# A change to a kernel

A Trainium2 kernel in Tile. Each change is traced through the code before it is run; then its result is given, and at the end why.

## The inputs

From the reference program:

~~~python
kernel_name = 'mk_perceiver_d1_seqx_r2_819b60'
~~~

The reference program's inputs, by name, type and shape:

~~~text
x: float32 [4, 128, 2048]
pos_BxS: int32 [4, 128]
ctx_1024: float32 [4, 2048, 512]
L0_xattn_attn_read_w: float32 [512, 3, 4]
L0_xattn_attn_read_g: float32 [1536]
L0_xattn_attn_read_b: float32 [1536]
L0_xattn_qkv_w: float32 [3, 512, 512]
L0_xattn_attn_wod_w: float32 [520, 512]
L0_xattn_attn_wab_w: float32 [112, 512]
L0_xattn_attn_wab_b: float32 [112]
L0_xattn_attn_du_w: float32 [512, 8]
L0_xattn_attn_du_b: float32 [512]
L0_xattn_mlp_read_w: float32 [512, 2, 4]
L0_xattn_mlp_read_g: float32 [1024]
L0_xattn_mlp_read_b: float32 [1024]
L0_xattn_mlp_wod_w: float32 [520, 2048]
L0_xattn_mlp_wab_w: float32 [112, 2048]
L0_xattn_mlp_wab_b: float32 [112]
L0_xattn_mlp_du_w: float32 [512, 8]
L0_xattn_mlp_du_b: float32 [512]
L0_attn_scales_q: float32 [16, 4096]
L0_attn_scales_k: float32 [16, 1024]
L0_attn_scales_v: float32 [16, 1024]
L0_attn_scales_o: float32 [32, 2048]
L0_attn_qw_q: int32 [2048, 4096]
L0_attn_qw_k: int32 [2048, 1024]
L0_attn_qw_v: int32 [2048, 1024]
L0_attn_qw_o: int32 [4096, 2048]
L0_ffn_base_w: float32 [2048, 2048]
L0_ffn_base_b: float32 [2048]
L0_ffn_A: float32 [64, 2048]
L0_ffn_B: float32 [16, 2048, 64]
L0_ffn_router_w: float32 [16, 2048]
~~~

## The kernel

This version passes the check below. Parts that the changes do not touch are left out, as marked.

~~~python
import math
from contextlib import ExitStack
import numpy as np
import concourse.bass as bass
import concourse.tile as tile
from concourse import mybir
# ... lines 7 to 12 stand in the diff
AX = mybir.AxisListType
P = 128
B, S = 4, 128
T = B * S
D = 2048
C = 4
H = D // C
HT = H // P
KT = D // P
NR = 120
# ... lines 23 to 28 stand in the diff
TWO_PI_3 = float(np.float32(2 * math.pi - TWO_PI_1 - 0.0019340515136718750))
MAGIC = 12582912.0
PI_IN = float(np.nextafter(np.float32(math.pi), np.float32(0)))
MASKED = -1e30
@with_exitstack
def tile_kernel(ctx: ExitStack, tc: tile.TileContext, io: dict):
    nc = tc.nc
# ... lines 36 to 45 stand in the diff
        return psum.tile([P, T], F32, tag="s", name="ps_s", bufs=2)
    def ps_t():
        return psum.tile([P, T], F32, tag="t", name="ps_t", bufs=2)
    def ps_o():
        return psum.tile([P, T], F32, tag="o", name="ps_o", bufs=1)
    def wt():
        return work.tile([P, T], F32, tag="w", name="w", bufs=6)
    def over(ap, n):
        return ap.unsqueeze(1).to_broadcast([ap.shape[0], n, ap.shape[1]])
    def heads(ap):
        return ap.rearrange("p (h k) -> p h k", k=P)
    def chunk(src, shape, dt=F32):
        n = math.prod(shape)
        t = wch.tile([P, D], dt, tag="wch", name="wch")
        nc.sync.dma_start(out=t[:, :n], in_=src)
        if len(shape) == 1:
            return t[:, :n]
        return t[:, :n].rearrange("p (a b) -> p a b", b=shape[-1])
    def param(name, shape):
        t = const.tile(shape, F32, tag=name, name=name)
# ... lines 66 to 72 stand in the diff
    make_identity(nc, ident)
    causal = const.tile([P, P], F32, tag="causal", name="causal")
    make_causal_mask(nc, causal, MASKED)
    ones_d = const.tile([P, P], F32, tag="ones_d", name="ones_d")
    nc.gpsimd.memset(ones_d, 1.0 / D)
    ones_h = const.tile([P, P], F32, tag="ones_h", name="ones_h")
    nc.gpsimd.memset(ones_h, 1.0 / H)
    rope_c = param("rope_c", [P, 4])
    w_rd_a = param("w_rd_a", [P, HT * 12])
    g_rd_a = param("g_rd_a", [P, 12])
    b_rd_a = param("b_rd_a", [P, 12])
    w_rd_m = param("w_rd_m", [P, HT * 8])
    g_rd_m = param("g_rd_m", [P, 8])
    b_rd_m = param("b_rd_m", [P, 8])
    base_b = param("base_b", [P, KT])
    def layernorm(src, dst, n, ones, gb=None):
        mu = ps_s()
        for k in range(n):
            nc.tensor.matmul(mu, ones, src[:, k, :], start=(k == 0), stop=(k == n - 1))
        var = ps_s()
        for g in range(0, n, 4):
            nc.vector.tensor_tensor(dst[:, g : g + 4, :], src[:, g : g + 4, :], over(mu, 4), ALU.subtract)
            for k in range(g, g + 4):
                sq = wt()
                nc.scalar.activation(sq, dst[:, k, :], AF.Square)
                nc.tensor.matmul(var, ones, sq, start=(k == 0), stop=(k == n - 1))
        rs = wt()
        nc.vector.tensor_scalar_add(rs, var, 1e-5)
        nc.scalar.activation(rs, rs, AF.Sqrt)
        rstd = wt()
        nc.vector.reciprocal(rstd, rs)
        for g in range(0, n, 4):
            nc.vector.tensor_tensor(dst[:, g : g + 4, :], dst[:, g : g + 4, :], over(rstd, 4), ALU.mult)
        if gb is not None:
            for k in range(n):
                nc.scalar.activation(
                    dst[:, k, :], dst[:, k, :], AF.Identity,
                    scale=gb[0][:, k : k + 1], bias=gb[1][:, k : k + 1],
                )
    def sin_cos(pool, ang, n, sign, name):
        out = []
        for phase in (0.25, 0.0):
            k = pool.tile([P, n], F32, tag="sc_k", name="sc_k")
            nc.vector.tensor_scalar(k, ang, 1.0 / (2 * math.pi), phase, ALU.mult, ALU.add)
# ... lines 117 to 119 left out
            nc.vector.scalar_tensor_tensor(r, k, -TWO_PI_1, ang, ALU.mult, ALU.add)
            nc.vector.scalar_tensor_tensor(r, k, -TWO_PI_2, r, ALU.mult, ALU.add)
            nc.vector.scalar_tensor_tensor(r, k, -TWO_PI_3, r, ALU.mult, ALU.add)
            if phase:
                nc.vector.tensor_scalar_add(r, r, math.pi / 2)
# ... lines 125 to 127 left out
            out.append(t)
        nc.vector.tensor_scalar(out[1], out[1], sign, None, ALU.mult)
        return out
    def softmax_t(sc, scale):
        s = work.tile([P, T], F32, tag="sm_s", name="sm_s")
        nc.vector.scalar_tensor_tensor(heads(s), heads(sc), scale, over(causal, 4), ALU.mult, ALU.add)
        nm = small.tile([P, 4], F32, tag="nm", name="nm")
        nc.vector.tensor_reduce(nm, heads(s), AX.X, ALU.max, negate=True)
        den = small.tile([P, 4], F32, tag="den", name="den")
        for h in range(4):
            nc.scalar.activation(
                s[:, h * P : (h + 1) * P], s[:, h * P : (h + 1) * P], AF.Exp,
                bias=nm[:, h : h + 1], accum_out=den[:, h : h + 1],
            )
        rd = small.tile([P, 4], F32, tag="rd", name="rd")
        nc.vector.reciprocal(rd, den)
        nc.vector.tensor_tensor(
            heads(s), heads(s), rd.unsqueeze(2).to_broadcast([P, 4, P]), ALU.mult
        )
        return s
    def transpose_4(s):
        tp = ps_t()
        for h in range(4):
            nc.tensor.transpose(tp[:, h * P : (h + 1) * P], s[:, h * P : (h + 1) * P], ident)
        pt = work.tile([P, T], F32, tag="sm_t", name="sm_t")
        nc.scalar.copy(pt, tp)
        return pt
    layernorm(R, N, KT, ones_d)
    def rat_read(y, o, w_rd, n_out, gb):
        for t in range(HT):
            for c in range(C):
                w = w_rd[:, t * 4 * n_out + o * 4 + c : t * 4 * n_out + o * 4 + c + 1]
                if c == 0:
                    nc.scalar.activation(y[:, t, :], N[:, t, :], AF.Copy, scale=w)
                else:
                    nc.vector.scalar_tensor_tensor(
                        y[:, t, :], N[:, 4 * c + t, :], w, y[:, t, :], ALU.mult, ALU.add
                    )
        layernorm(y, y, HT, ones_h, gb)
    def softplus(pool, out, x, n):
        e = pool.tile([P, T], F32, tag="sp_e", name="sp_e")[:n]
        nc.scalar.activation(e, x, AF.Abs)
        nc.scalar.activation(e, e, AF.Exp, scale=-1.0)
        u = pool.tile([P, T], F32, tag="sp_u", name="sp_u")[:n]
        nc.vector.tensor_scalar_add(u, e, 1.0)
        nc.vector.scalar_tensor_tensor(e, u, -1.0, e, ALU.add, ALU.subtract)
        nc.scalar.activation(u, u, AF.Ln)
        nc.vector.tensor_sub(u, u, e)
        nc.vector.scalar_tensor_tensor(out, x, 0.0, u, ALU.max, ALU.add)
    def rat_write(pool, y, nk, wod, wcat, name):
        ab_b = pool.tile([NR, 1], F32, tag="ab_b", name="ab_b")
        nc.vector.memset(ab_b, 0.0)
        nc.sync.dma_start(out=ab_b[8:NR, :], in_=io[f"wab_b_{name}"])
        du_w = pool.tile([8, H], F32, tag="du_w", name="du_w")
        nc.sync.dma_start(out=du_w, in_=io[f"du_w_{name}"])
        du_b = pool.tile([P, HT], F32, tag="du_b", name="du_b")
        nc.sync.dma_start(out=du_b, in_=io[f"du_b_{name}"])
        sel = pool.tile([NR, 7 * P], F32, tag="sel", name="sel")
        nc.sync.dma_start(out=sel, in_=io["sel"])
        pc = ps_mm()[:NR]
# ... lines 188 to 190 left out
        nc.scalar.activation(ab, pc, AF.Identity, bias=ab_b)
# ... lines 192 to 196 left out
        for c in range(3):
            cs = slice(c * T, (c + 1) * T)
            pa = ps_s()
            nc.tensor.matmul(pa, sel[:, c * P : (c + 1) * P], sp, start=True, stop=True)
            nc.scalar.mul(a_neg[:, cs], pa, -1.0)
            den = wt()
            nc.vector.tensor_scalar_add(den, a_neg[:, cs], -1e-5)
            rec = wt()
            nc.vector.reciprocal(rec, den)
            pb = ps_t()
            nc.tensor.matmul(pb, sel[:, (3 + c) * P : (4 + c) * P], ab, start=True, stop=True)
            nc.vector.tensor_mul(gain[:, cs], pb, rec)
        pk = ps_o()
        nc.tensor.matmul(pk, sel[:, 6 * P : 7 * P], ab, start=True, stop=True)
        nc.scalar.copy(skip, pk)
# ... lines 212 to 214 left out
        for t in range(HT):
            w = wod(t)
            po = ps_mm()
            for k in range(nk):
                nc.tensor.matmul(po, w[:, k, :], y[:, k, :], start=(k == 0), stop=(k == nk - 1))
            out = wt()
            nc.scalar.copy(out, po)
            pd = ps_s()
            nc.tensor.matmul(pd, du_w[:, t * P : (t + 1) * P], ab[0:8, :], start=True, stop=True)
            xd = wt()
            nc.scalar.activation(xd, pd, AF.Identity, bias=du_b[:, t : t + 1])
            delta = wt()
            softplus(pool, delta, xd, P)
            abar = pool.tile([P, 3 * T], F32, tag="abar", name="abar", bufs=2)
            nc.vector.tensor_tensor(by_c(abar), by_c(a_neg), over(delta, 3), ALU.mult)
            nc.scalar.activation(abar, abar, AF.Exp)
            e1 = pool.tile([P, 3 * T], F32, tag="e1", name="e1")
            nc.vector.scalar_tensor_tensor(e1, abar, -1.0, gain, ALU.add, ALU.mult)
            nc.vector.tensor_tensor(by_c(e1), by_c(e1), over(out, 3), ALU.mult)
            nc.gpsimd.tensor_tensor(n4[:, 0:3, t, :], n4[:, 0:3, t, :], by_c(abar), ALU.mult)
            nc.vector.tensor_tensor(n4[:, 0:3, t, :], n4[:, 0:3, t, :], by_c(e1), ALU.add)
            s1 = pool.tile([P, T], F32, tag="s1", name="s1", bufs=2)
            nc.gpsimd.tensor_tensor(s1, delta, skip, ALU.mult)
            nc.gpsimd.tensor_tensor(s1, s1, out, ALU.mult)
            nc.gpsimd.tensor_tensor(n4[:, 3, t, :], n4[:, 3, t, :], s1, ALU.add)
    with tc.tile_pool(name="mix", bufs=1) as mix:
        oT = mix.tile([P, HT, T], F32, tag="oT", name="oT")
        with tc.tile_pool(name="xa", bufs=1) as xa:
            perm = xa.tile([P, P], F32, tag="perm", name="perm")
            nc.sync.dma_start(out=perm, in_=io["perm"])
            posi = xa.tile([P, T], I32, tag="posi", name="posi")
            nc.sync.dma_start(out=posi, in_=io["pos"].to_broadcast([P, T]))
            ang = xa.tile([P, T], F32, tag="ang", name="ang")
            nc.vector.tensor_copy(ang, posi)
            nc.vector.tensor_scalar(ang, ang, rope_c[:, 0:1], None, ALU.mult)
            cos1, sin1 = sin_cos(xa, ang, T, rope_c[:, 1:2], "r1_")
            idx = xa.tile([P, S], I32, tag="idx", name="idx")
            nc.gpsimd.iota(idx, [[1, S]], base=0, channel_multiplier=0)
            ang2 = xa.tile([P, S], F32, tag="ang2", name="ang2")
            nc.vector.tensor_copy(ang2, idx)
            nc.vector.tensor_scalar(ang2, ang2, rope_c[:, 2:3], None, ALU.mult)
            cos2, sin2 = sin_cos(xa, ang2, S, rope_c[:, 3:4], "r2_")
            qT = xa.tile([P, HT, T], F32, tag="qT", name="qT")
            kbd = [xa.tile([P, B, 4, P], F32, tag=f"kbd{j}", name=f"kbd{j}") for j in range(HT)]
            for j in range(HT):
                nc.gpsimd.memset(kbd[j], 0.0)
            vsb = xa.tile([P, B, H], F32, tag="vsb", name="vsb")
            for o in range(3):
                y = xa.tile([P, HT, T], F32, tag="y", name="y", bufs=2)
                rat_read(y, o, w_rd_a, 3, (g_rd_a[:, 4 * o : 4 * o + 4], b_rd_a[:, 4 * o : 4 * o + 4]))
                w = chunk(io["w_qkv"][o], [HT, H])
                if o == 2:
                    for b in range(B):
                        pv = ps_mm()
                        for k in range(HT):
                            nc.tensor.matmul(
                                pv, y[:, k, b * S : (b + 1) * S], w[:, k, :],
                                start=(k == 0), stop=(k == HT - 1),
                            )
                        nc.scalar.copy(vsb[:, b, :], pv)
                    continue
                for j in range(HT):
                    pq = ps_mm()
                    for k in range(HT):
                        nc.tensor.matmul(
                            pq, w[:, k, j * P : (j + 1) * P], y[:, k, :],
                            start=(k == 0), stop=(k == HT - 1),
                        )
                    raw = wt()
                    nc.scalar.copy(raw, pq)
                    sw = ps_t()
                    nc.tensor.matmul(sw, perm, raw, start=True, stop=True)
                    a = wt()
                    nc.vector.tensor_mul(a, raw, cos1)
                    bb = wt()
                    nc.vector.tensor_mul(bb, sw, sin1)
                    if o == 0:
                        nc.vector.tensor_add(qT[:, j, :], a, bb)
                    else:
                        for h in range(4):
                            r = slice(32 * h, 32 * h + 32)
                            nc.vector.tensor_add(
                                kbd[j][r, :, h, :],
                                a[r].rearrange("p (b s) -> p b s", s=S),
                                bb[r].rearrange("p (b s) -> p b s", s=S),
                            )
            def scores_1(b, j):
                sc = ps_s()
                nc.tensor.matmul(
                    sc, qT[:, j, b * S : (b + 1) * S],
                    kbd[j][:, b].rearrange("p h k -> p (h k)"), start=True, stop=True,
                )
                return b, j, softmax_t(sc, 1.0 / math.sqrt(32.0))
            def values_1(b, j, s):
                pt = transpose_4(s)
                po = ps_o()
                for h in range(4):
                    nc.tensor.matmul(
                        po[32 * h : 32 * h + 32, 0:S],
                        vsb[:, b, j * P + 32 * h : j * P + 32 * h + 32],
                        pt[:, h * P : (h + 1) * P], start=True, stop=True,
                    )
                nc.vector.tensor_copy(oT[:, j, b * S : (b + 1) * S], po[:, 0:S])
            todo = None
            for b in range(B):
                for j in range(HT):
                    nxt = scores_1(b, j)
                    if todo is not None:
# ... lines 323 to 325 left out
        with tc.tile_pool(name="rw", bufs=1) as rw:
            wcat = rw.tile([P, HT, NR], F32, tag="wcat_a", name="wcat_a")
            nc.sync.dma_start(out=wcat, in_=io["w_cat_a"])
            wod_a = chunk(io["w_od_a"], [HT, H])
            rat_write(rw, oT, HT, lambda t: wod_a[:, :, t * P : (t + 1) * P], wcat, "a")
    with tc.tile_pool(name="mlp", bufs=1) as mlp:
        mT = mlp.tile([P, MT, T], F32, tag="mT", name="mT")
        with tc.tile_pool(name="mrd", bufs=1) as mrd:
            ys = []
            for o in range(2):
                y = mrd.tile([P, HT, T], F32, tag=f"y{o}", name=f"y{o}")
                rat_read(y, o, w_rd_m, 2, (g_rd_m[:, 4 * o : 4 * o + 4], b_rd_m[:, 4 * o : 4 * o + 4]))
                ys.append(y)
            for mg in range(MT // 4):
                w2 = [chunk(io["w_ctx"][o, mg], [HT, 4 * P]) for o in range(2)]
                for m in range(4):
                    pg = []
                    for o in range(2):
                        pm = ps_mm()
                        for k in range(HT):
                            nc.tensor.matmul(
                                pm, w2[o][:, k, m * P : (m + 1) * P], ys[o][:, k, :],
                                start=(k == 0), stop=(k == HT - 1),
                            )
                        pg.append(pm)
                    sg = wt()
                    nc.scalar.activation(sg, pg[0], AF.Sigmoid)
                    nc.vector.tensor_mul(sg, pg[0], sg)
                    nc.vector.tensor_mul(mT[:, 4 * mg + m, :], pg[1], sg)
        with tc.tile_pool(name="rw2", bufs=1) as rw:
            wcat = rw.tile([P, MT, NR], F32, tag="wcat_m", name="wcat_m")
            nc.sync.dma_start(out=wcat, in_=io["w_cat_m"])
# ... lines 358 to 536 stand in the diff
                    ALU.mult,
# ... lines 538 to 562 stand in the diff
    def feats(w, axis):
        w = np.moveaxis(w, axis, 0)
        w = w.reshape((HT, P, C) + w.shape[1:])
        return np.moveaxis(np.moveaxis(w, 2, 0), (0, 1, 2), (axis, axis + 1, axis + 2))
    def rows(w):
        return w.reshape(-1, P, w.shape[1]).transpose(1, 0, 2)
    x = a["x"].reshape(T, D)
    n["x"] = ca(feats(x, 1).transpose(3, 1, 2, 0).reshape(P, KT, T))
    n["pos"] = ca(a["pos_BxS"].reshape(1, T))
    p = np.arange(P)
    half = np.float32(16)
    inv1 = (np.float32(1) / np.float32(10000) ** (np.arange(16, dtype=np.float32) / half)).astype(np.float32)
    inv2 = (np.float32(1) / np.float32(10000) ** (np.arange(0, 128, 2, dtype=np.float32) / np.float32(128))).astype(np.float32)
    n["rope_c"] = ca(
        np.stack([inv1[p % 16], np.where(p % 32 < 16, -1, 1), inv2[p % 64], np.where(p < 64, -1, 1)], 1).astype(np.float32)
    )
    n["perm"] = (p[:, None] == (p[None, :] ^ 16)).astype(np.float32)
    sel = np.zeros((NR, 7, P), np.float32)
    for c in range(3):
        sel[8 + (p % 16) * 3 + c, c, p] = 1
        sel[56 + (p % 16) * 3 + c, 3 + c, p] = 1
    sel[104 + p % 16, 6, p] = 1
    n["sel"] = sel.reshape(NR, 7 * P)
    for s, k, o in (("a", "attn", 3), ("m", "mlp", 2)):
        f = lambda name: a[f"L0_xattn_{k}_{name}"]
        n[f"w_rd_{s}"] = ca(f("read_w").reshape(HT, P, o * C).transpose(1, 0, 2).reshape(P, -1))
        n[f"g_rd_{s}"] = ca(f("read_g").reshape(o * HT, P).T)
        n[f"b_rd_{s}"] = ca(f("read_b").reshape(o * HT, P).T)
        n[f"w_cat_{s}"] = ca(rows(np.concatenate([f("wod_w")[H:], f("wab_w")], 0).T))
        n[f"wab_b_{s}"] = ca(f("wab_b").reshape(-1, 1))
        n[f"du_w_{s}"] = ca(f("du_w").T)
        n[f"du_b_{s}"] = ca(f("du_b").reshape(HT, P).T)
    n["w_od_a"] = ca(rows(a["L0_xattn_attn_wod_w"][:H].T).reshape(P, -1))
    w = rows(a["L0_xattn_mlp_wod_w"][:H].T).reshape(P, MT, HT, P)
    n["w_od_m"] = ca(w.transpose(2, 0, 1, 3).reshape(HT, P, -1))
# ... lines 598 to 619 stand in the diff
    from concourse.bass_utils import run_bass_kernel_spmd
    arrays = _layout({k: np.asarray(v) for k, v in inputs.items()})
    nc = bacc.Bacc("TRN2", target_bir_lowering=False, num_devices=1)
    io = {
        k: nc.dram_tensor(f"in_{k}", v.shape, mybir.dt.from_np(v.dtype), kind="ExternalInput").ap()
        for k, v in arrays.items()
    }
    io["out"] = nc.dram_tensor("out_0", (KT, P, T), F32, kind="ExternalOutput").ap()
    with tile.TileContext(nc) as tc:
        tile_kernel(tc, io)
    r = run_bass_kernel_spmd(nc, [{f"in_{k}": v for k, v in arrays.items()}], core_ids=[0])
    out = np.asarray(r.results[0]["out_0"]).reshape(C, HT, P, T)
    return np.ascontiguousarray(out.transpose(3, 1, 2, 0)).reshape(B, S, D)
~~~

## The check

Each version is built for the chip and then run in the instruction-level simulator with its race detector on. The run must end, and the outputs must be finite and agree with the reference within bounds. A version can fail by a data race, a semaphore race, a deadlock, NaN or inf, wrong values, a read of memory that it has not written, or a refusal by the build. The simulator fills memory that was never written with NaN and refuses most reads of bytes that still belong to an earlier tile. Tile gives a tile its slot at its first write; tiles of one tag take their slots in the order in which the code first writes them, while other ready work may be reordered; a deadlock over slots is found when the kernel is built.

## Change 1, to the kernel above

~~~diff
--- before.py
+++ after.py
@@ -7,6 +7,7 @@
 from concourse.masks import make_causal_mask, make_identity
 from concourse._compat import with_exitstack
 F32 = mybir.dt.float32
+F32R = mybir.dt.float32r
 I32 = mybir.dt.int32
 AF = mybir.ActivationFunctionType
 ALU = mybir.AluOpType
@@ -23,6 +24,9 @@
 MT = 16
 NH, NKV = 32, 8
 HEADS = NH // NKV
+NU = NH + 2 * NKV
+NP = 6
+OUT_P = (1, 4, 6)
 E, RK = 16, 64
 TWO_PI_1 = 6.28125
 TWO_PI_2 = float(np.float32(0.0019340515136718750))
@@ -36,10 +40,12 @@
     PSUM = bass.MemoryType.PSUM
     const = ctx.enter_context(tc.tile_pool(name="const", bufs=1))
     big = ctx.enter_context(tc.tile_pool(name="big", bufs=1))
-    wch = ctx.enter_context(tc.tile_pool(name="wch", bufs=3))
-    work = ctx.enter_context(tc.tile_pool(name="work", bufs=2))
-    small = ctx.enter_context(tc.tile_pool(name="small", bufs=4))
-    psum = ctx.enter_context(tc.tile_pool(name="psum", bufs=2, space=PSUM))
+    first = ExitStack()
+    hid = first.enter_context(tc.tile_pool(name="hid", bufs=1))
+    wch = first.enter_context(tc.tile_pool(name="wch", bufs=3))
+    work = first.enter_context(tc.tile_pool(name="work", bufs=2))
+    small = first.enter_context(tc.tile_pool(name="small", bufs=4))
+    psum = first.enter_context(tc.tile_pool(name="psum", bufs=2, space=PSUM))
     def ps_mm():
         return psum.tile([P, T], F32, tag="mm", name="ps_mm", bufs=3)
     def ps_s():
@@ -66,7 +72,7 @@
         nc.sync.dma_start(out=t, in_=io[name])
         return t
     R = big.tile([P, KT, T], F32, tag="R", name="R")
-    N = big.tile([P, KT, T], F32, tag="N", name="N")
+    N = hid.tile([P, KT, T], F32, tag="N", name="N")
     for c in range(C):
         nc.sync.dma_start(out=R[:, 4 * c : 4 * c + 4, :], in_=io["x"][:, 4 * c : 4 * c + 4, :])
     ident = const.tile([P, P], F32, tag="ident", name="ident")
@@ -358,179 +364,285 @@
             rat_write(rw, mT, MT, lambda t: chunk(io["w_od_m"][t], [MT, P]), wcat, "m")
     for g in range(0, KT, 4):
         nc.vector.tensor_add(R[:, g : g + 4, :], R[:, g : g + 4, :], N[:, g : g + 4, :])
-    layernorm(R, N, KT, ones_d)
-    with tc.tile_pool(name="ga", bufs=2) as ga:
-        oT2 = ga.tile([P, NH // 2, T], F32, tag="oT2", name="oT2", bufs=1)
-        def project(w_name, s_name, head):
-            wi = chunk(io[w_name][head], [4, T], I32)
-            sc = ga.tile([P, HT, P], F32, tag="sc", name="sc")
-            for pb in range(4):
-                nc.sync.dma_start(
-                    out=sc[32 * pb : 32 * pb + 32],
-                    in_=io[s_name][head, pb : pb + 1].to_broadcast([32, HT, P]),
+    first.close()
+    norm = ctx.enter_context(tc.tile_pool(name="norm", bufs=1))
+    tiny = ctx.enter_context(tc.tile_pool(name="tiny", bufs=4))
+    ps = ctx.enter_context(tc.tile_pool(name="ps", bufs=1, space=PSUM))
+    Nh = norm.tile([P, KT, T], F32R, tag="Nh", name="Nh")
+    Nl = norm.tile([P, KT, T], F32R, tag="Nl", name="Nl")
+    def ps_u():
+        return ps.tile([P, T], F32, tag="u", name="ps_u", bufs=5)
+    def ps_a():
+        return ps.tile([P, T], F32, tag="a", name="ps_a", bufs=3)
+    def split(hi, lo, x):
+        nc.scalar.copy(hi, x)
+        nc.vector.tensor_tensor(lo, x, hi.bitcast(F32), ALU.subtract)
+    def norm_split(pool, grouped):
+        for b in range(B):
+            bs = slice(b * S, (b + 1) * S)
+            stats = tiny.tile([P, HT, 6], F32, tag="stats", name="stats")
+            tok = []
+            for t in range(HT):
+                tp = ps_u()
+                for c in range(C):
+                    nc.tensor.transpose(tp[:, c * P : (c + 1) * P], R[:, 4 * c + t, bs], ident)
+                nc.vector.bn_stats(stats[:, t, :], tp)
+                tok.append(tp)
+            mv = tiny.tile([P, 2], F32, tag="mv", name="mv")
+            nc.vector.bn_aggr(mv, stats.rearrange("p t s -> p (t s)"))
+            rs = tiny.tile([P, 1], F32, tag="rs", name="rs")
+            nc.vector.tensor_scalar_add(rs, mv[:, 1:2], 1e-5)
+            nc.scalar.activation(rs, rs, AF.Sqrt)
+            nc.vector.reciprocal(rs, rs)
+            nm = tiny.tile([P, 1], F32, tag="nmr", name="nmr")
+            nc.vector.scalar_tensor_tensor(nm, mv[:, 0:1], -1.0, rs, ALU.mult, ALU.mult)
+            z = pool.tile([P, HT, C, P], F32, tag="z_tok", name="z_tok", bufs=2)
+            for t in range(HT):
+                nc.scalar.activation(
+                    z[:, t].rearrange("p c k -> p (c k)"), tok[t], AF.Identity, scale=rs, bias=nm
                 )
-            pq = ps_mm()
-            for half in range(2):
-                wf = ga.tile([P, 2, T], F32, tag="wf", name="wf", bufs=3)
-                nc.vector.scalar_tensor_tensor(
-                    wf, wi[:, 2 * half : 2 * half + 2, :], -8.0,
-                    over(sc.rearrange("p t m -> p (t m)"), 2), ALU.add, ALU.mult,
+            for q in range(HT):
+                tp = ps_a()
+                for i in range(4):
+                    src = z[:, q, :, 32 * i : 32 * i + 32] if grouped else z[:, i, q, :]
+                    nc.tensor.transpose(tp[:, i * P : (i + 1) * P], src, ident)
+                split(Nh[:, 4 * q : 4 * q + 4, bs], Nl[:, 4 * q : 4 * q + 4, bs], heads(tp))
+    with tc.tile_pool(name="ga", bufs=1) as ga:
+        s_h = ga.tile([P, NU * KT], F32, tag="s_h", name="s_h")
+        nc.sync.dma_start(out=s_h, in_=io["s_h"])
+        s_o = ga.tile([P, NH * KT], F32, tag="s_o", name="s_o")
+        nc.sync.dma_start(out=s_o, in_=io["s_o"])
+        ident_r = ga.tile([P, P], F32R, tag="ident_r", name="ident_r")
+        nc.vector.tensor_copy(ident_r, ident)
+        causal_r = ga.tile([P, B, P], F32R, tag="causal_r", name="causal_r")
+        nc.vector.tensor_copy(causal_r, over(causal, B))
+        with tc.tile_pool(name="ln2", bufs=1) as ln2:
+            norm_split(ln2, True)
+        def weights(src, lo, n):
+            wi = ga.tile([P, 6 * P], I32, tag="wi", name="wi", bufs=4)
+            nc.sync.dma_start(out=wi[:, : n * P], in_=src[:, lo * P : (lo + n) * P])
+            w = ga.tile([P, 6 * P], F32R, tag="wq", name="wq", bufs=6)
+            nc.scalar.activation(w[:, : n * P], wi[:, : n * P], AF.Copy, bias=-8.0)
+            return [w[:, i * P : (i + 1) * P] for i in range(n)]
+        def product(w, hi, lo):
+            pm = ps_u()
+            nc.tensor.matmul(pm, w, hi, start=True, stop=False)
+            nc.tensor.matmul(pm, w, lo, start=False, stop=True)
+            return pm
+        def tmp(tag, bufs):
+            return ga.tile([P, T], F32, tag=tag, name=tag, bufs=bufs)
+        def add_d(acc, pm, s):
+            nc.vector.scalar_tensor_tensor(acc, pm, s, acc, ALU.mult, ALU.add)
+        def add_p(acc, pm, s):
+            t = tmp("scaled", 4)
+            nc.scalar.activation(t, pm, AF.Copy, scale=s)
+            nc.gpsimd.tensor_tensor(acc, acc, t, ALU.add)
+        accs = {}
+        def head_p(u):
+            w = weights(io["w_h"][u], 0, NP)
+            acc = accs[u] = tmp("acc", 3)
+            def unit(g):
+                pm = product(w[g], Nh[:, g, :], Nl[:, g, :])
+                s = s_h[:, u * KT + g : u * KT + g + 1]
+                if g == 0:
+                    nc.scalar.activation(acc, pm, AF.Copy, scale=s)
+                else:
+                    add_p(acc, pm, s)
+            return [lambda g=g: unit(g) for g in range(NP)]
+        def head_d(u):
+            nd = (KT - NP) // 2
+            w = weights(io["w_h"][u], NP, nd) + weights(io["w_h"][u], NP + nd, nd)
+            acc = accs[u]
+            def unit(g):
+                pm = product(w[g - NP], Nh[:, g, :], Nl[:, g, :])
+                add_d(acc, pm, s_h[:, u * KT + g : u * KT + g + 1])
+            return [lambda g=g: unit(g) for g in range(NP, KT)]
+        def rope_2(acc, tag, bufs):
+            sw = tmp("swap", 2)
+            nc.sync.dma_start(out=sw[0:64], in_=acc[64:128])
+            nc.sync.dma_start(out=sw[64:128], in_=acc[0:64])
+            a = tmp(tag, bufs)
+            nc.vector.tensor_tensor(heads(a), heads(acc), over(cos2, B), ALU.mult)
+            nc.vector.tensor_tensor(heads(sw), heads(sw), over(sin2, B), ALU.mult)
+            nc.vector.tensor_add(a, a, sw)
+            return a
+        keys, vals, queries, outs = {}, {}, {}, {}
+        def head_end(u):
+            g, i = divmod(u, 2 + HEADS)
+            acc = accs.pop(u)
+            if i == 0:
+                keys[g] = rope_2(acc, "kT", 2)
+            elif i == 1:
+                tp = ps_a()
+                for b in range(B):
+                    nc.tensor.transpose(tp[:, b * P : (b + 1) * P], acc[:, b * S : (b + 1) * S], ident)
+                vals[g] = tmp("v", 2)
+                nc.scalar.copy(vals[g], tp)
+            else:
+                queries[HEADS * g + i - 2] = rope_2(acc, "qT", 3)
+        probs = {}
+        def scores_2(h):
+            sc = ps_a()
+            q, k = queries.pop(h), keys[h // HEADS]
+            nc.tensor.matmul(sc, ident_r, causal_r.rearrange("p b k -> p (b k)"), start=True, stop=False)
+            for b in range(B):
+                bs = slice(b * S, (b + 1) * S)
+                nc.tensor.matmul(sc[:, bs], q[:, bs], k[:, bs], start=False, stop=(b == B - 1))
+            nm = tiny.tile([P, B], F32, tag="nm2", name="nm2")
+            nc.vector.tensor_reduce(nm, heads(sc), AX.X, ALU.max, negate=True)
+            nc.vector.tensor_scalar(nm, nm, 1.0 / math.sqrt(128.0), None, ALU.mult)
+            s = tmp("soft", 2)
+            den = tiny.tile([P, B], F32, tag="den2", name="den2")
+            for b in range(B):
+                bs = slice(b * S, (b + 1) * S)
+                nc.scalar.activation(
+                    s[:, bs], sc[:, bs], AF.Exp, scale=1.0 / math.sqrt(128.0),
+                    bias=nm[:, b : b + 1], accum_out=den[:, b : b + 1],
                 )
-                for c in range(2):
-                    for t in range(HT):
-                        k = (2 * half + c) * HT + t
-                        nc.tensor.matmul(
-                            pq, wf[:, c, t * P : (t + 1) * P], N[:, k, :],
-                            start=(k == 0), stop=(k == KT - 1),
-                        )
-            return pq
-        def rope_2(pq, tag, bufs):
-            sw = wt()
-            nc.scalar.copy(sw[0:64], pq[64:128])
-            nc.scalar.copy(sw[64:128], pq[0:64])
-            a = wt()
-            nc.vector.tensor_tensor(heads(a), heads(pq), over(cos2, B), ALU.mult)
-            nc.vector.tensor_tensor(heads(sw), heads(sw), over(sin2, B), ALU.mult)
-            q = ga.tile([P, T], F32, tag=tag, name=tag, bufs=bufs)
-            nc.vector.tensor_add(q, a, sw)
-            return q
-        def group_steps(g, got):
-            def key():
-                got["k"] = rope_2(project("w_k", "s_k", g), "kT", 2)
-            def value():
-                pv = project("w_v", "s_v", g)
-                vt = wt()
-                nc.scalar.copy(vt, pv)
-                tp = ps_t()
-                for b in range(B):
-                    nc.tensor.transpose(tp[:, b * P : (b + 1) * P], vt[:, b * S : (b + 1) * S], ident)
-                v = ga.tile([P, T], F32, tag="v", name="v")
-                nc.scalar.copy(v, tp)
-                got["v"] = v
-            def query(i):
-                got["q"].append(rope_2(project("w_q", "s_q", g * HEADS + i), "qT2", 2 * HEADS))
-            got["q"] = []
-            return [key, value] + [lambda i=i: query(i) for i in range(HEADS)]
-        def attend(g, got):
-            state = {}
-            def scores(b):
+            rd = tiny.tile([P, B], F32, tag="rd2", name="rd2")
+            nc.vector.reciprocal(rd, den)
+            nc.vector.tensor_tensor(heads(s), heads(s), rd.unsqueeze(2).to_broadcast([P, B, P]), ALU.mult)
+            probs[h] = s
+        def values_2(h):
+            s, v = probs.pop(h), vals[h // HEADS]
+            tp = ps_a()
+            for b in range(B):
                 bs = slice(b * S, (b + 1) * S)
-                sc = ps_s()
-                for h in range(HEADS):
-                    nc.tensor.matmul(
-                        sc[:, h * P : (h + 1) * P], got["q"][h][:, bs], got["k"][:, bs],
-                        start=True, stop=True,
-                    )
-                state[b] = softmax_t(sc, 1.0 / math.sqrt(128.0))
-            def values(b):
-                pt = transpose_4(state.pop(b))
-                po = ps_o()
-                nc.tensor.matmul(po, got["v"][:, b * P : (b + 1) * P], pt, start=True, stop=True)
-                h0 = (g % (NKV // 2)) * HEADS
-                nc.vector.tensor_copy(oT2[:, h0 : h0 + HEADS, b * S : (b + 1) * S], heads(po))
-            def step(i):
-                if i > 0:
-                    values(i - 1)
-                if i < B:
-                    scores(i)
-            return [lambda i=i: step(i) for i in range(B + 1)]
-        def output_half(hh):
-            for m in range(KT):
-                wi = chunk(io["w_o"][hh, m], [D], I32)
-                pm = ps_mm()
-                for q in range(2):
-                    so = ga.tile([P, D // 2], F32, tag="so", name="so")
-                    nc.sync.dma_start(
-                        out=so, in_=io["s_o"][hh, m, q : q + 1].to_broadcast([P, D // 2])
-                    )
-                    wf = ga.tile([P, D // 2], F32, tag="wf", name="wf", bufs=3)
-                    nc.vector.scalar_tensor_tensor(
-                        wf, wi[:, q * (D // 2) : (q + 1) * (D // 2)], -8.0, so, ALU.add, ALU.mult
-                    )
-                    for i in range(8):
-                        k = 8 * q + i
-                        nc.tensor.matmul(
-                            pm, wf[:, i * P : (i + 1) * P], oT2[:, k, :],
-                            start=(k == 0), stop=(k == NH // 2 - 1),
-                        )
-                nc.vector.tensor_add(R[:, m, :], pm, R[:, m, :])
-        before = {}
-        for step in group_steps(0, before):
-            step()
-        for g in range(NKV):
-            after = {}
-            steps = attend(g, before)
-            ahead = group_steps(g + 1, after) if g + 1 < NKV else []
-            for i in range(max(len(steps), len(ahead))):
-                if i < len(ahead):
-                    ahead[i]()
-                if i < len(steps):
-                    steps[i]()
-            if g % (NKV // 2) == NKV // 2 - 1:
-                output_half(g // (NKV // 2))
-            before = after
-    layernorm(R, N, KT, ones_d)
+                nc.tensor.transpose(tp[:, bs], s[:, bs], ident)
+            pt = tmp("softT", 2)
+            nc.scalar.copy(pt, tp)
+            po = ps_a()
+            for b in range(B):
+                bs = slice(b * S, (b + 1) * S)
+                nc.tensor.matmul(po[:, bs], v[:, bs], pt[:, bs], start=True, stop=True)
+            oh = ga.tile([P, T], F32R, tag="oh", name="oh", bufs=3)
+            ol = ga.tile([P, T], F32R, tag="ol", name="ol", bufs=3)
+            split(oh, ol, po)
+            outs[h] = (oh, ol)
+        loaded = {}
+        def out_unit(h, m):
+            if m not in loaded.setdefault(h, {}):
+                n = min(6, KT - m)
+                for i, w in enumerate(weights(io["w_o"][h], m, n)):
+                    loaded[h][m + i] = w
+            hi, lo = outs[h]
+            pm = product(loaded[h][m], hi, lo)
+            s = s_o[:, h * KT + m : h * KT + m + 1]
+            (add_p if m % 8 in OUT_P else add_d)(R[:, m, :], pm, s)
+        def spread(*lists):
+            keyed = [((i + 0.5) / len(l), n, f) for n, l in enumerate(lists) for i, f in enumerate(l)]
+            return [f for _, _, f in sorted(keyed, key=lambda k: k[:2])]
+        pending = []
+        attend = []
+        last = NU + 2
+        for j in range(last + 1):
+            steps = [head_d(j - 1) if 0 < j <= NU else [], head_p(j) if j < NU else []]
+            n_out = 11 if j < NU else len(pending)
+            steps.append([lambda a=a: out_unit(*a) for a in pending[:n_out]])
+            del pending[:n_out]
+            order = spread(*steps)
+            due = attend.pop(0) if attend else None
+            for i, f in enumerate(order):
+                if due is not None and i == len(order) * 5 // 16:
+                    scores_2(due)
+                if due is not None and i == len(order) * 12 // 16:
+                    values_2(due)
+                f()
+            if due is not None and not order:
+                scores_2(due)
+                values_2(due)
+            if due is not None:
+                pending += [(due, m) for m in range(KT)]
+            if 0 < j <= NU:
+                head_end(j - 1)
+                g, i = divmod(j - 1, 2 + HEADS)
+                if i >= 2:
+                    attend.append(HEADS * g + i - 2)
+        assert not pending and not attend
     with tc.tile_pool(name="ff", bufs=1) as ff:
-        w_ar = ff.tile([P, KT, RK + E], F32, tag="w_ar", name="w_ar")
-        nc.sync.dma_start(out=w_ar, in_=io["w_ar"])
+        def split_w(src, n):
+            w = ff.tile([P, 8 * P], F32, tag="w3", name="w3", bufs=3)[:, :n]
+            nc.sync.dma_start(out=w, in_=src)
+            wh = ff.tile([P, 8 * P], F32R, tag="w3h", name="w3h", bufs=3)[:, :n]
+            wl = ff.tile([P, 8 * P], F32R, tag="w3l", name="w3l", bufs=3)[:, :n]
+            split(wh, wl, w)
+            return wh, wl
+        def three(out, wh, wl, xh, xl, start, stop):
+            nc.tensor.matmul(out, wh, xh, start=start, stop=False)
+            nc.tensor.matmul(out, wh, xl, start=False, stop=False)
+            nc.tensor.matmul(out, wl, xh, start=False, stop=stop)
         lr = ff.tile([P, B, RK + E], F32, tag="lr", name="lr")
-        for b in range(B):
-            pr = ps_s()
-            for k in range(KT):
-                nc.tensor.matmul(
-                    pr[:, 0 : RK + E], N[:, k, b * S : (b + 1) * S], w_ar[:, k, :],
-                    start=(k == 0), stop=(k == KT - 1),
-                )
-            nc.scalar.copy(lr[:, b, :], pr[:, 0 : RK + E])
+        with tc.tile_pool(name="ln3", bufs=1) as ln3:
+            norm_split(ln3, False)
+        M80 = RK + E
+        pr = ps_a()[:M80]
+        for half in range(2):
+            wh, wl = split_w(io["w_ar"][:, half * 8 * M80 : (half + 1) * 8 * M80], 8 * M80)
+            for i in range(8):
+                k = 8 * half + i
+                ws = slice(i * M80, (i + 1) * M80)
+                three(pr, wh[:, ws], wl[:, ws], Nh[:, k, :], Nl[:, k, :], k == 0, k == KT - 1)
+        lrT = ff.tile([M80, T], F32, tag="lrT", name="lrT")
+        nc.scalar.copy(lrT, pr)
         def tok(name, n=E):
             return ff.tile([P, B, n], F32, tag=name, name=name)
         def wide(ap):
             return ap.to_broadcast([P, B, E])
         V = nc.vector
-        iot_i = ff.tile([P, B, E], I32, tag="iot_i", name="iot_i")
-        nc.gpsimd.iota(iot_i, [[0, B], [1, E]], base=0, channel_multiplier=0)
-        iot = tok("iot")
-        V.tensor_copy(iot, iot_i)
-        pr_, mx, sm = tok("prob"), tok("mx", 1), tok("sm", 1)
-        V.tensor_reduce(mx, lr[:, :, RK:], AX.X, ALU.max)
-        V.tensor_tensor(pr_, lr[:, :, RK:], wide(mx), ALU.subtract)
-        nc.scalar.activation(pr_, pr_, AF.Exp)
-        V.tensor_reduce(sm, pr_, AX.X, ALU.add)
-        V.reciprocal(sm, sm)
-        V.tensor_tensor(pr_, pr_, wide(sm), ALU.mult)
-        comb, tot = tok("comb"), tok("tot", 1)
-        for n in range(2):
-            m, eq, first, one = tok(f"m{n}", 1), tok(f"eq{n}"), tok(f"first{n}", 1), tok(f"one{n}")
-            V.tensor_reduce(m, pr_, AX.X, ALU.max)
-            V.tensor_tensor(eq, pr_, wide(m), ALU.is_equal)
-            V.tensor_scalar(eq, eq, -float(E), None, ALU.mult)
-            V.tensor_tensor(eq, eq, iot, ALU.add)
-            V.tensor_reduce(first, eq, AX.X, ALU.min)
-            V.tensor_tensor(one, eq, wide(first), ALU.is_equal)
-            if n == 0:
-                V.tensor_tensor(comb, one, wide(m), ALU.mult)
-                V.tensor_copy(tot, m)
-                V.tensor_scalar(one, one, -4.0, None, ALU.mult)
-                V.tensor_tensor(pr_, pr_, one, ALU.add)
-            else:
-                V.tensor_tensor(one, one, wide(m), ALU.mult)
-                V.tensor_tensor(comb, comb, one, ALU.add)
-                V.tensor_tensor(tot, tot, m, ALU.add)
-        V.tensor_scalar_add(tot, tot, 1e-6)
-        V.reciprocal(tot, tot)
-        V.tensor_scalar(tot, tot, 0.5, None, ALU.mult)
-        V.tensor_tensor(comb, comb, wide(tot), ALU.mult)
         def base(m):
-            w = chunk(io["w_base"][m], [KT, P])
-            pm = ps_mm()
-            for k in range(KT):
-                nc.tensor.matmul(pm, w[:, k, :], N[:, k, :], start=(k == 0), stop=False)
+            pm = ps_u()
+            for half in range(2):
+                wh, wl = split_w(io["w_base"][m][:, half * 8 * P : (half + 1) * 8 * P], 8 * P)
+                for i in range(8):
+                    k = 8 * half + i
+                    w = slice(i * P, (i + 1) * P)
+                    three(pm, wh[:, w], wl[:, w], Nh[:, k, :], Nl[:, k, :], k == 0, False)
             return pm
-        zT = ff.tile([P, E * RK // P, T], F32, tag="zT", name="zT")
-        def experts_in():
+        def route():
+            tp = ps_a()
+            for b in range(B):
+                nc.tensor.transpose(tp[:, b * M80 : (b + 1) * M80], lrT[:, b * S : (b + 1) * S], ident[:M80, :M80])
+            nc.scalar.copy(lr.rearrange("p b n -> p (b n)"), tp[:, : B * M80])
+            iot_i = ff.tile([P, B, E], I32, tag="iot_i", name="iot_i")
+            nc.gpsimd.iota(iot_i, [[0, B], [1, E]], base=0, channel_multiplier=0)
+            iot = tok("iot")
+            V.tensor_copy(iot, iot_i)
+            pr_, mx, sm = tok("prob"), tok("mx", 1), tok("sm", 1)
+            V.tensor_reduce(mx, lr[:, :, RK:], AX.X, ALU.max)
+            V.tensor_tensor(pr_, lr[:, :, RK:], wide(mx), ALU.subtract)
+            nc.scalar.activation(pr_, pr_, AF.Exp)
+            V.tensor_reduce(sm, pr_, AX.X, ALU.add)
+            V.reciprocal(sm, sm)
+            V.tensor_tensor(pr_, pr_, wide(sm), ALU.mult)
+            comb, tot = tok("comb"), tok("tot", 1)
+            for n in range(2):
+                m, eq, first_, one = tok(f"m{n}", 1), tok(f"eq{n}"), tok(f"first{n}", 1), tok(f"one{n}")
+                V.tensor_reduce(m, pr_, AX.X, ALU.max)
+                V.tensor_tensor(eq, pr_, wide(m), ALU.is_equal)
+                V.tensor_scalar(eq, eq, -float(E), None, ALU.mult)
+                V.tensor_tensor(eq, eq, iot, ALU.add)
+                V.tensor_reduce(first_, eq, AX.X, ALU.min)
+                V.tensor_tensor(one, eq, wide(first_), ALU.is_equal)
+                if n == 0:
+                    V.tensor_tensor(comb, one, wide(m), ALU.mult)
+                    V.tensor_copy(tot, m)
+                    V.tensor_scalar(one, one, -4.0, None, ALU.mult)
+                    V.tensor_tensor(pr_, pr_, one, ALU.add)
+                else:
+                    V.tensor_tensor(one, one, wide(m), ALU.mult)
+                    V.tensor_tensor(comb, comb, one, ALU.add)
+                    V.tensor_tensor(tot, tot, m, ALU.add)
+            V.tensor_scalar_add(tot, tot, 1e-6)
+            V.reciprocal(tot, tot)
+            V.tensor_scalar(tot, tot, 0.5, None, ALU.mult)
+            V.tensor_tensor(comb, comb, wide(tot), ALU.mult)
+            return comb
+        zh = ff.tile([P, E * RK // P, T], F32R, tag="zh", name="zh")
+        zl = ff.tile([P, E * RK // P, T], F32R, tag="zl", name="zl")
+        def experts_in(comb):
             for b in range(B):
                 z = ff.tile([P, E, RK], F32, tag="z", name="z", bufs=2)
-                V.tensor_tensor(
+                nc.gpsimd.tensor_tensor(
                     z,
                     comb[:, b, :].unsqueeze(2).to_broadcast([P, E, RK]),
                     over(lr[:, b, 0:RK], E),
@@ -538,25 +650,27 @@
                 )
                 zf = z.rearrange("p e r -> p (e r)")
                 for q in range(2):
-                    tp = ps_t()
+                    tp = ps_a()
                     for i in range(4):
                         k = 4 * q + i
                         nc.tensor.transpose(tp[:, i * P : (i + 1) * P], zf[:, k * P : (k + 1) * P], ident)
-                    nc.scalar.copy(zT[:, 4 * q : 4 * q + 4, b * S : (b + 1) * S], heads(tp))
+                    zs = (slice(None), slice(4 * q, 4 * q + 4), slice(b * S, (b + 1) * S))
+                    split(zh[zs], zl[zs], heads(tp))
         def finish(m, pm):
-            w = ff.tile([P, 8, P], F32, tag="w_lora", name="w_lora", bufs=3)
-            nc.sync.dma_start(out=w, in_=io["w_lora"][m])
+            wh, wl = split_w(io["w_lora"][m], 8 * P)
             for k in range(8):
-                nc.tensor.matmul(pm, w[:, k, :], zT[:, k, :], start=False, stop=(k == 7))
+                w = slice(k * P, (k + 1) * P)
+                three(pm, wh[:, w], wl[:, w], zh[:, k, :], zl[:, k, :], False, k == 7)
             y = ff.tile([P, T], F32, tag="y_out", name="y_out", bufs=3)
             V.scalar_tensor_tensor(y, pm, base_b[:, m : m + 1], R[:, m, :], ALU.add, ALU.add)
             nc.sync.dma_start(out=io["out"][m], in_=y)
-        ready = [base(0), base(1)]
-        experts_in()
+        comb = route()
+        ready = [base(0), base(1), base(2)]
+        experts_in(comb)
         for m in range(KT):
             finish(m, ready.pop(0))
-            if m + 2 < KT:
-                ready.append(base(m + 2))
+            if m + 3 < KT:
+                ready.append(base(m + 3))
 def _layout(a):
     n = {}
     ca = np.ascontiguousarray
@@ -598,22 +712,25 @@
     n["w_qkv"] = ca(a["L0_xattn_qkv_w"].reshape(3, H, HT, P).transpose(0, 3, 2, 1).reshape(3, P, -1))
     w = a["ctx_1024"][:2].reshape(2, 4, 4 * P, HT, P)
     n["w_ctx"] = ca(w.transpose(0, 1, 4, 3, 2).reshape(2, 4, P, -1))
-    for s, heads in (("q", NH), ("k", NKV), ("v", NKV)):
-        w = feats(a[f"L0_attn_qw_{s}"], 0).reshape(C, HT, P, heads, P)
-        n[f"w_{s}"] = ca(w.transpose(3, 2, 0, 1, 4).reshape(heads, P, -1))
-        w = a[f"L0_attn_scales_{s}"].reshape(HT, 4, heads, P)
-        n[f"s_{s}"] = ca(w.transpose(2, 1, 0, 3))
-    w = feats(a["L0_attn_qw_o"], 1).reshape(2, NH // 2, P, KT, P)
-    n["w_o"] = ca(w.transpose(0, 3, 2, 1, 4).reshape(2, KT, P, -1))
-    w = feats(a["L0_attn_scales_o"], 1).reshape(2, NH // 2, KT, P)
-    n["s_o"] = ca(w.transpose(0, 2, 1, 3).reshape(2, KT, 2, -1))
+    def grouped(w):
+        return w.reshape(KT, 32, C, -1).transpose(0, 2, 1, 3).reshape(KT, P, -1)
+    def by_group(q, k, v, split):
+        q, k, v = (split(w).reshape((NKV, -1) + split(w).shape[1:]) for w in (q, k, v))
+        return np.concatenate([k, v, q], 1).reshape((NU,) + q.shape[2:])
+    f = lambda name: [a[f"L0_attn_{name}_{s}"] for s in "qkv"]
+    w = by_group(*f("qw"), lambda w: grouped(w).reshape(KT, P, -1, P).transpose(2, 1, 0, 3))
+    n["w_h"] = ca(w.reshape(NU, P, -1))
+    w = by_group(*f("scales"), lambda w: w.reshape(KT, -1, P).transpose(1, 2, 0))
+    n["s_h"] = ca(w.transpose(1, 0, 2).reshape(P, -1))
+    n["w_o"] = ca(feats(a["L0_attn_qw_o"], 1).reshape(NH, P, -1))
+    n["s_o"] = ca(feats(a["L0_attn_scales_o"], 1).reshape(NH * KT, P).T)
     w = np.concatenate([a["L0_ffn_A"], a["L0_ffn_router_w"]], 0).T
-    n["w_ar"] = ca(feats(w, 0).reshape(KT, P, RK + E).transpose(1, 0, 2))
+    n["w_ar"] = ca(feats(w, 0).reshape(KT, P, RK + E).transpose(1, 0, 2).reshape(P, -1))
     w = feats(feats(a["L0_ffn_base_w"], 1), 0).reshape(KT, P, KT, P)
     n["w_base"] = ca(w.transpose(0, 3, 2, 1).reshape(KT, P, -1))
     n["base_b"] = ca(feats(a["L0_ffn_base_b"], 0).reshape(KT, P).T)
     w = feats(a["L0_ffn_B"], 1).reshape(E, KT, P, RK).transpose(1, 0, 3, 2)
-    n["w_lora"] = ca(w.reshape(KT, 8, P, P).transpose(0, 2, 1, 3))
+    n["w_lora"] = ca(w.reshape(KT, 8, P, P).transpose(0, 2, 1, 3).reshape(KT, P, -1))
     return n
 def kernel(**inputs):
     import concourse.bacc as bacc
~~~

### Trace

1. Hunks in order.
- `F32R`, and constants `NU` = 48, `NP` = 6, `OUT_P`.
- `hid`, `wch`, `work`, `small`, `psum` move to the stack `first`; `N` moves to `hid`.
- `first.close()`; new pools `norm`, `tiny`, `ps`; `Nh`, `Nl` in F32R; PSUM tags `u` (5) and `a` (3); `split`, `norm_split`.
- Pool `ga`: `s_h`, `s_o`, `ident_r`, `causal_r`, tags `wi` 4, `wq` 6, `acc` 3, `scaled` 4, `swap` 2, `kT` 2, `v` 2, `qT` 3, `soft` 2, `softT` 2, `oh`/`ol` 3; a schedule over j = 0..50.
- `rope_2` swaps halves by DMA and reads `cos2`, `sin2`.
- Pool `ff`: `split_w`, `three`, `lrT`, `route`, `zh`/`zl`, a GpSimd multiply, three bases ahead.
- Host layouts `w_h`, `s_h`, `w_o`, `s_o`, flattened `w_ar`, `w_lora`.

2. Pool lifetimes. After `first.close()` no new line calls `ps_s`, `wt`, `chunk` or `layernorm`. `cos2` and `sin2` come from `sin_cos(xa, ...)`; the lines that allocate the result (125 to 127) are left out. The removed `rope_2` also read them after `xa` closed, so `xa` likely does not hold them in the passing code. Whether their pool is among those now closed is not printed.

3. PSUM space. `u` 5 + `a` 3 = 8 tiles of [128, 512] fp32, 2 KiB each, 8 banks. The old pool held 3 + 2 + 2 + 1 = 8 and is closed first. In `norm_split` four `tok` tiles live at once in five slots, released by the `z` activations, which need no further `u` slot.

4. SBUF space in `ga`, KiB per partition. `R` 32, `Nh`+`Nl` 64, `s_h` 3, `s_o` 2, `ident_r` 0.5, `causal_r` 2, `wi` 12, `wq` 18, temporaries (3+4+2+2+2+3+2+2) × 2 = 40, `oh`/`ol` 12, `z_tok` 16: 201.5. Constants: four [P, P] tiles 2048 B, parameters under 1 KiB, `cos2`/`sin2` 1024 B, `tiny` about 1 KiB. In bytes: 206336 + 2048 + at most about 1000 + 1024 + about 1200 = at most about 211600 against about 212992. It fits narrowly; if `cos1`/`sin1` (4096 B) share the constant pool it does not, and those lines are unprinted. In `ff`: 96 + 36 (`w3*`) + 32 (`zh`,`zl`) + 16 + 2 + 1.25 + 8 + 6 + small tiles, near 199 plus constants.

5. Operands of `norm_split(ln2, True)`. The line is `src = z[:, q, :, 32 * i : 32 * i + 32] if grouped else z[:, i, q, :]`, then `nc.tensor.transpose(tp[:, i * P : (i + 1) * P], src, ident)`. `z` is [128, 4, 4, 128]. For q = 0, i = 0 the source is [128, 4, 32], steps 128 and 1: four runs of 32 elements, which cannot be merged into one dim. Every transpose of the passing code takes a 2-D contiguous [128, 128] slice. Is this source legal? The Trainium skill, "TensorE: Matmul & The Clock Gate", describes a transpose as a matmul `in.T @ identity`, so the data stands in the stationary position, and it describes the weight load in terms of columns with one column step. A source with two free dims in that position, against a 2-D output [128, 128], is a form no printed passing line uses. Whether the builder flattens it, the Trainium skill does not say. The suspicion stays open.

6. F32R operands. `split` writes `hi` with ScalarE and `lo` with VectorE, both outputs typed F32R, and reads `hi.bitcast(F32)` beside `x`. With `x` = `heads(tp)` only one input is in PSUM, as allowed. No DMA has an F32R destination: `wi` is I32 and `w3` is F32, both from the sync queue without a cast. `hi + lo` rebuilds `x`; the weights −8..7 are exact. In `scores_2` an F32R matmul opens the group with `start=True` over all 512 columns and four F32 matmuls add with `start=False` onto set bits. In `pr = ps_a()[:M80]` F32R matmuls have 80 output partitions. The passing code holds no F32R at all, so none of these forms has been built before.

7. `bn_stats(stats[:, t, :], tp)` reads 512 columns from PSUM, four groups of equal count, aggregated to mean and variance over 2048 features. `nm` = −mean·rstd, so `z` = (x − mean)·rstd. That matches `layernorm` without gain.

8. Layout. `tok[t]` block c, column k is feature (t·128 + k)·4 + c. Grouped source (q, i), element (c, r): feature 128·(4q + i) + 4r + c at partition 32c + r. Host `grouped` maps row (g, r, c) to (g, c, r): equal. Ungrouped: tile q, block i holds c = q, t = i, index 4c + t, as in `R`. `s_h` is [P, u·16 + g]; `s_o` is [P, h·16 + m] with m = 4c + t. Both agree with their reads.

9. Schedule by hand. Unit u = 2 (head 0) ends at j = 3, is due at j = 4, and its outputs join `pending` afterwards. Per six trips 64 outputs arrive and 66 drain. j = 5: 16 → 5, +16 = 21; j = 6: 10 + 16 = 26; j = 7: 15 + 16 = 31; j = 8: 20; j = 9: 9; j = 10: 0, +16. Head 31 (u = 47) is due at j = 49 and drains at j = 50: both lists end empty. With 16 to 27 steps the indices 5/16 and 12/16 differ and exist.

10. Slots. `oh` of head 3 is written at j = 7 and reuses head 0's slot, finished at j = 6. `acc`: u and u − 1 live, three slots. `kT` of group g + 1 is written at end of j = 6g + 7 into the other slot. `wq`: each trip loads three tiles first, then up to about three out tiles. At j = 6 the trip loads d1, d2, p, with head 0's third tile, then head 1's tile; the slot six writes back belongs to j = 5's tiles, whose matmuls precede it. At j = 7, d1 reuses j = 5's last out tile (m 6..11, ended early in j = 6). A tile carried over a trip boundary, such as head 1's m 6..11 loaded late in j = 6, is finished at the start of j = 7, three or four writes later. No cycle appears on these trips.

11. `ff`. Three `u` tiles are open with `stop=False` in separate banks; `finish` adds with `start=False`. `w3*` tiles are consumed in order. The GpSimd operands `comb`, `lr`, `z`, `acc`, `R` lie in SBUF. `route` writes and reads 320 columns of `tp`.

12. Weighing. Indices, slots and accumulation close. Open points: the two-dim transpose source of step 5, the new F32R forms of step 6, the SBUF total within about 1.4 KiB of the limit in step 4, all met at build; then the unprinted home of `cos2`. The build-time points come first and are three in number, with step 5 the strongest. The forecast is a refusal by the build.

Verdict before the run: the build refuses it (chance of passing: 42 in 100).

### Result

The version was refused by the build.

~~~text
AssertionError: matmul: the stationary operand (lhsT) lowers to [[2048, 128], [128, 4], [1, 32]], which must be a [K, M] pattern with exactly one free dimension (got 3 dims including the partition dim); slice or rearrange lhsT so its free dims merge (the compiler back end: "RHS AP can only have one free dimension")
  line 746, in kernel: tile_kernel(tc, io)
  line 420, in tile_kernel: norm_split(ln2, True)
  line 408, in norm_split: nc.tensor.transpose(tp[:, i * P : (i + 1) * P], src, ident)
~~~

## Trying a fix

Step 5 found it: `[[2048, 128], [128, 4], [1, 32]]` is the grouped `src` of `norm_split(ln2, True)`, with 2048 elements per row of `z`, four blocks c and 32 elements each. The repair can order `z` before that transpose; the normalising activation already writes it.

~~~diff
--- before.py
+++ after.py
@@ -399,11 +399,15 @@
             z = pool.tile([P, HT, C, P], F32, tag="z_tok", name="z_tok", bufs=2)
             for t in range(HT):
-                nc.scalar.activation(
-                    z[:, t].rearrange("p c k -> p (c k)"), tok[t], AF.Identity, scale=rs, bias=nm
-                )
+                if grouped:
+                    z_out = z[:, t].rearrange("p i (c r) -> p c i r", c=C)
+                    z_in = tok[t].rearrange("p (c i r) -> p c i r", c=C, i=4)
+                else:
+                    z_out = z[:, t].rearrange("p c k -> p (c k)")
+                    z_in = tok[t]
+                nc.scalar.activation(z_out, z_in, AF.Identity, scale=rs, bias=nm)
             for q in range(HT):
                 tp = ps_a()
                 for i in range(4):
-                    src = z[:, q, :, 32 * i : 32 * i + 32] if grouped else z[:, i, q, :]
+                    src = z[:, q, i, :] if grouped else z[:, i, q, :]
                     nc.tensor.transpose(tp[:, i * P : (i + 1) * P], src, ident)
                 split(Nh[:, 4 * q : 4 * q + 4, bs], Nl[:, 4 * q : 4 * q + 4, bs], heads(tp))
~~~

The grouped activation now stores column 128c + 32i + r at 128i + 32c + r, so `z[:, q, i, :]` is one run of 128 and keeps the host's order. The other printed stationary operands have one free dim. No tile grows. The activation gains a pattern of three free dims, within four step pairs. The F32R forms, the narrow SBUF total and the home of `cos2`, hidden so far by the refusal, hold the chance down. Chance of passing: 66 in 100.

The patched version was refused by the build.

~~~text
ValueError: Not enough space for pool "ln2" with 16 kb per partition, max_allocated=0 in MemoryType.SB. There was 13.625 kb per partition left
  Pool allocated at kernel.py:423
  line 750, in kernel: tile_kernel(tc, io)
~~~

### A second try, on top of the first

The first fault is gone: the transposes no longer stop the build, and the space shortage it hid now shows, the open point of step 4. `ln2` holds only `z_tok`: 4 × 4 × 128 fp32 is 8 KiB, two buffers 16 KiB, against 13.625 KiB left, so 2.375 KiB are missing. `ga` is still open around it, and its tags take 5 + 2.5 + 12 + 18 + 40 + 12 = 89.5 KiB. `R`, `Nh` and `Nl` take 96 more; the constants likely include `cos1` and `sin1`. The new nested pool set it off. In `ff` the tags sum to about 87.5 KiB, leaving about 15.6 KiB for `ln3`, also too little. A repair must free both places. One buffer of `z_tok` does so in the line both pools share and leaves the depths of the main schedule alone.

~~~diff
--- before.py
+++ after.py
@@ -397,5 +397,5 @@
             nm = tiny.tile([P, 1], F32, tag="nmr", name="nmr")
             nc.vector.scalar_tensor_tensor(nm, mv[:, 0:1], -1.0, rs, ALU.mult, ALU.mult)
-            z = pool.tile([P, HT, C, P], F32, tag="z_tok", name="z_tok", bufs=2)
+            z = pool.tile([P, HT, C, P], F32, tag="z_tok", name="z_tok", bufs=1)
             for t in range(HT):
                 if grouped:
~~~

`ln2` and `ln3` shrink to 8 KiB, against 13.625 and about 15.6 KiB. With one buffer, batch b + 1 writes `z` after the transposes of batch b have read it; those need only `a` slots, which `split` frees, and earlier instructions stand ahead in the code, so no slot cycle arises. The F32R matmuls, their mixture with F32 in one group and the slots of the long schedule remain unproven and keep the forecast moderate. Chance of passing: 66 in 100.

The patched version passed the check.

The run confirms both edits together; the patched version was not run on a chip. The patch cures the fault and keeps the regrouping. One buffer gives up overlap between batches on `z_tok`. Cutting `wi` to 3 buffers would free 3 KiB in `ga`, but nothing in `ff`. That `cos1` and `sin1` lie among the constants is a guess at left-out lines. No run tested the shortage reckoned for `ln3`.

## Why change 1 failed

The Trainium skill's "TensorE: Matmul & The Clock Gate" gives a transpose as `in.T @ identity` and a matmul as `lhsT.T @ rhs`, which makes `src` the stationary operand. The first message supplies the deciding rule: lhsT has exactly one free dimension. The kernel before the change met it with contiguous slices.

The second message's rule is that a nested pool must fit beside every pool still open around it.

On a chip. The build refuses this version, so no program exists and nothing reaches a chip.

The trace in hindsight. Step 5 decided the first refusal: it named the operand and its two free dims, and left open whether the build takes them. Step 4 named the doubt behind the second.

False steps:
- Step 4, "It fits narrowly": the first patched version, whose tiles have the same sizes, did not fit. The gap to its total is near the 4096 B that it set aside as a condition. Step 12's "within about 1.4 KiB of the limit" falls with it: the pool was 2.375 KiB short.
- Step 9, "16 to 27 steps": j = 48 has 10 + 21 = 31.
- Step 9, "66 drain": 66 is the capacity; j = 10 finds only 9 pending, so 64 drain over j = 5 to 10.
- Step 10, "head 1's m 6..11 loaded late in j = 6": j = 6 drains head 0's m 11..15 and head 1's m 0..5, so that tile loads at j = 7.
- Step 10, "belongs to j = 5's tiles": six writes before j = 6's first tile is j = 4's `head_p` tile.
- Step 10, "each trip loads three tiles first, then up to about three out tiles": j = 0 loads one tile first, j = 48 loads two and then four out tiles, and j = 49 and 50 load only out tiles.

Steps 2 and 4 rested on left-out lines. The patched version keeps the `cos2` reads and the F32R forms of step 6 and passed, so neither was a fault for the check.

To carry over. When a change feeds a sliced multi-dimensional tile to `nc.tensor.transpose` or as a matmul's lhsT, write out its steps and counts and check that the free dims merge into one. A regrouping of columns can be done in the engine write that produces the tile. Where a space total leaves a slim margin and some allocations are unprinted, count the margin as open, and check every pool that the same allocating line fills.
